# # Reordering the tail prologue: batches 0–5 of the MLP and 0–3 of the router unrolled singly across ScalarE, TensorE and VectorE, with a new MLP output bank map and a later start of the pair turns

A Trainium2 kernel in raw Bass, reviewed for correctness before it was run.

## The reference

~~~python
import numpy as np
import jax
import jax.numpy as jnp
def _softmax(x, axis=-1):
    return jax.nn.softmax(x, axis=axis)
def _gelu(x):
    return jax.nn.gelu(x, approximate=True)
def _silu(x):
    return jax.nn.silu(x)
def _sigmoid(x):
    return jax.nn.sigmoid(x)
def _layernorm(x, axis=-1, eps=1e-05):
    m = jnp.mean(x, axis=axis, keepdims=True)
    v = jnp.var(x, axis=axis, keepdims=True)
    return (x - m) / jnp.sqrt(v + eps)
def _scatter_add(tgt, idx, src, axis=0):
    return tgt.at[idx].add(src)
def _segment_sum(src, seg, n):
    return jax.ops.segment_sum(src, seg, n)
kernel_name = 'mk_adaln_d1_jaxref_r8_c929d4'
def setup_inputs(seed: int=0):
    np.random.seed(seed)
    _w = jnp.asarray
    def _L0_attn_setup():
        import jax, jax.numpy as jnp
        import numpy as np
        import math
        EMBED = 128
        HEADS = 16
        HEAD_DIM = EMBED // HEADS
        HIDDEN = 512
        NUM_BUCKETS = 32
        MAX_DISTANCE = 128
        LN_EPS = 1e-06
        KQ_EPS = 1e-06
        def _rms_norm(xs, weight):
            xf = xs.astype(jnp.float32)
            var = jnp.mean(jnp.square(xf), axis=-1, keepdims=True)
            ys = xs * jax.lax.rsqrt(var + LN_EPS) * weight
            return ys.astype(xs.dtype)
        def _normalize_kq(kq):
            ss = jnp.sum(jnp.square(kq), axis=-1, keepdims=True)
            return kq * jax.lax.rsqrt(ss + KQ_EPS)
        def _rel_position_bucket(rp):
            rp = -jnp.minimum(rp, 0)
            max_exact = NUM_BUCKETS // 2
            is_small = rp < max_exact
            safe = jnp.maximum(rp, 1).astype(jnp.float32)
            large = max_exact + (jnp.log(safe / max_exact) / math.log(MAX_DISTANCE / max_exact) * (NUM_BUCKETS - max_exact)).astype(jnp.int32)
            large = jnp.minimum(large, NUM_BUCKETS - 1)
            return jnp.where(is_small, rp, large)
        key = jax.random.key(seed)
        ks = jax.random.split(key, 8)
        B, S = (2, 256)
        w = 0.02
        return {'x': jax.random.normal(ks[0], (B, S, EMBED), dtype=jnp.float32), 'ln1_w': jnp.ones((EMBED,), jnp.float32), 'Wq': jax.random.normal(ks[1], (EMBED, EMBED), jnp.float32) * w, 'Wk': jax.random.normal(ks[2], (EMBED, EMBED), jnp.float32) * w, 'Wv': jax.random.normal(ks[3], (EMBED, EMBED), jnp.float32) * w, 'rel_bias': jax.random.normal(ks[4], (NUM_BUCKETS, HEADS), jnp.float32) * w, 'scale': jnp.ones((HEADS,), jnp.float32), 'Wo': jax.random.normal(ks[5], (EMBED, EMBED), jnp.float32) * w, 'ln2_w': jnp.ones((EMBED,), jnp.float32), 'W1': jax.random.normal(ks[6], (EMBED, HIDDEN), jnp.float32) * w, 'W2': jax.random.normal(ks[7], (HIDDEN, EMBED), jnp.float32) * w}
    _L0_attn_in = _L0_attn_setup()
    def _L0_ffn_setup():
        import jax, jax.numpy as jnp
        import numpy as np
        E = 32
        K = 4
        H = 128
        I = 96
        ROUTED_SCALING_FACTOR = 1.0
        key = jax.random.key(seed)
        k0, k1, k2, k3, k4, k5 = jax.random.split(key, 6)
        return {'hidden_states': jax.random.normal(k0, (1, 256, H), jnp.float32), 'gate_w': jax.random.normal(k1, (E, H), jnp.float32) * 0.02, 'w1': jax.random.normal(k2, (E, H, I), jnp.float32) * 0.02, 'w3': jax.random.normal(k3, (E, H, I), jnp.float32) * 0.02, 'w2': jax.random.normal(k4, (E, I, H), jnp.float32) * 0.02, 'e_bias': jax.random.normal(k5, (E,), jnp.float32) * 0.02}
    _L0_ffn_in = _L0_ffn_setup()
    _L0_c = _w((lambda *s: np.random.randn(*s).astype(np.float32) * 0.05)(16, 128))
    _L0_wmod = _w((lambda *s: np.random.randn(*s).astype(np.float32) * 0.05)(128, 6 * 128) * 128 ** (-0.5))
    _d = {'L0_attn_x': _L0_attn_in['x'], 'L0_attn_ln1_w': _L0_attn_in['ln1_w'], 'L0_attn_Wq': _L0_attn_in['Wq'], 'L0_attn_Wk': _L0_attn_in['Wk'], 'L0_attn_Wv': _L0_attn_in['Wv'], 'L0_attn_rel_bias': _L0_attn_in['rel_bias'], 'L0_attn_scale': _L0_attn_in['scale'], 'L0_attn_Wo': _L0_attn_in['Wo'], 'L0_attn_ln2_w': _L0_attn_in['ln2_w'], 'L0_attn_W1': _L0_attn_in['W1'], 'L0_attn_W2': _L0_attn_in['W2'], 'L0_ffn_gate_w': _L0_ffn_in['gate_w'], 'L0_ffn_w1': _L0_ffn_in['w1'], 'L0_ffn_w3': _L0_ffn_in['w3'], 'L0_ffn_w2': _L0_ffn_in['w2'], 'L0_ffn_e_bias': _L0_ffn_in['e_bias'], 'L0_c': _L0_c, 'L0_wmod': _L0_wmod}
    _x0 = _d['L0_attn_x']
    _d['L0_attn_x'] = jax.random.normal(jax.random.fold_in(jax.random.key(seed), 1), (16, 256, 128), dtype=_x0.dtype)
    del _x0
    return _d
def reference(L0_attn_x, L0_attn_ln1_w, L0_attn_Wq, L0_attn_Wk, L0_attn_Wv, L0_attn_rel_bias, L0_attn_scale, L0_attn_Wo, L0_attn_ln2_w, L0_attn_W1, L0_attn_W2, L0_ffn_gate_w, L0_ffn_w1, L0_ffn_w3, L0_ffn_w2, L0_ffn_e_bias, L0_c, L0_wmod):
    def _L0_attn_ref(x, ln1_w, Wq, Wk, Wv, rel_bias, scale, Wo, ln2_w, W1, W2):
        import jax, jax.numpy as jnp
        import numpy as np
        import math
        EMBED = 128
        HEADS = 16
        HEAD_DIM = EMBED // HEADS
        HIDDEN = 512
        NUM_BUCKETS = 32
        MAX_DISTANCE = 128
        LN_EPS = 1e-06
        KQ_EPS = 1e-06
        def _rms_norm(xs, weight):
            xf = xs.astype(jnp.float32)
            var = jnp.mean(jnp.square(xf), axis=-1, keepdims=True)
            ys = xs * jax.lax.rsqrt(var + LN_EPS) * weight
            return ys.astype(xs.dtype)
        def _normalize_kq(kq):
            ss = jnp.sum(jnp.square(kq), axis=-1, keepdims=True)
            return kq * jax.lax.rsqrt(ss + KQ_EPS)
        def _rel_position_bucket(rp):
            rp = -jnp.minimum(rp, 0)
            max_exact = NUM_BUCKETS // 2
            is_small = rp < max_exact
            safe = jnp.maximum(rp, 1).astype(jnp.float32)
            large = max_exact + (jnp.log(safe / max_exact) / math.log(MAX_DISTANCE / max_exact) * (NUM_BUCKETS - max_exact)).astype(jnp.int32)
            large = jnp.minimum(large, NUM_BUCKETS - 1)
            return jnp.where(is_small, rp, large)
        B, S, E = x.shape
        xn = _rms_norm(x, ln1_w)
        q = (xn @ Wq).reshape(B, S, HEADS, HEAD_DIM)
        k = (xn @ Wk).reshape(B, S, HEADS, HEAD_DIM)
        v = (xn @ Wv).reshape(B, S, HEADS, HEAD_DIM)
        q = _normalize_kq(q)
        k = _normalize_kq(k)
        pos = jnp.arange(S, dtype=jnp.int32)
        bucket = _rel_position_bucket(pos[None, :] - pos[:, None])
        bias = rel_bias[bucket]
        bias = jnp.transpose(bias, (2, 0, 1))[None]
        attn = jnp.einsum('bqhd,bkhd->bhqk', q, k) + bias
        attn = attn * scale[None, :, None, None]
        causal = pos[None, :] - pos[:, None] < 0
        attn = jnp.where(causal[None, None], attn, -1000000.0)
        attn = jax.nn.softmax(attn, axis=-1)
        y = jnp.einsum('bhqk,bkhd->bqhd', attn, v).reshape(B, S, E)
        y = y @ Wo + x
        z = _rms_norm(y, ln2_w)
        z = jax.nn.relu(z @ W1) @ W2
        return z + y
    def _L0_ffn_ref(hidden_states, gate_w, w1, w3, w2, e_bias):
        import jax, jax.numpy as jnp
        import numpy as np
        E = 32
        K = 4
        H = 128
        I = 96
        ROUTED_SCALING_FACTOR = 1.0
        orig_shape = hidden_states.shape
        x = hidden_states.reshape(-1, orig_shape[-1])
        T = x.shape[0]
        router_logits = x @ gate_w.T
        scores = jax.nn.sigmoid(router_logits.astype(jnp.float32))
        _, topk_ids = jax.lax.top_k(scores + e_bias[None, :], K)
        topk_w = jnp.take_along_axis(scores, topk_ids, axis=1)
        topk_w = topk_w / jnp.sum(topk_w, axis=1, keepdims=True)
        combine = jnp.zeros((T, E), jnp.float32).at[jnp.arange(T)[:, None], topk_ids].add(topk_w)
        g = jnp.einsum('th,ehi->tei', x, w1)
        u = jnp.einsum('th,ehi->tei', x, w3)
        a = jax.nn.silu(g) * u * combine[:, :, None].astype(x.dtype)
        out = jnp.einsum('tei,eih->th', a, w2)
        out = out * ROUTED_SCALING_FACTOR
        return out.reshape(orig_shape)
    x = L0_attn_x
    mod = (_silu(L0_c) @ L0_wmod).reshape(L0_c.shape[0], 6, 1, -1)
    sa, ca, ga, sb, cb, gb = (mod[:, 0], mod[:, 1], mod[:, 2], mod[:, 3], mod[:, 4], mod[:, 5])
    ga = (2 * (ga >= 0) - 1) * jnp.maximum(jnp.abs(ga), 0.25)
    gb = (2 * (gb >= 0) - 1) * jnp.maximum(jnp.abs(gb), 0.25)
    h = _layernorm(x, axis=-1) * (1 + ca) + sa
    x = x + ga * _L0_attn_ref(h, L0_attn_ln1_w, L0_attn_Wq, L0_attn_Wk, L0_attn_Wv, L0_attn_rel_bias, L0_attn_scale, L0_attn_Wo, L0_attn_ln2_w, L0_attn_W1, L0_attn_W2)
    h = _layernorm(x, axis=-1) * (1 + cb) + sb
    x = x + gb * _L0_ffn_ref(h, L0_ffn_gate_w, L0_ffn_w1, L0_ffn_w3, L0_ffn_w2, L0_ffn_e_bias)
    return x
_drawn_inputs = setup_inputs
def setup_inputs(seed=0):
    import zlib
    import numpy as np
    out = dict(_drawn_inputs(seed))
    spreads = {'L0_attn_ln1_w': (1.0, 0.6), 'L0_attn_scale': (1.0, 0.6), 'L0_attn_ln2_w': (1.0, 0.6)}
    factors = {'L0_attn_Wq': 8.0,
     'L0_attn_Wk': 8.0,
     'L0_attn_Wv': 8.0,
     'L0_attn_rel_bias': 8.0,
     'L0_attn_Wo': 8.0,
     'L0_attn_W1': 3.719,
     'L0_attn_W2': 3.129,
     'L0_ffn_gate_w': 8.0,
     'L0_ffn_w1': 8.0,
     'L0_ffn_w3': 8.0,
     'L0_ffn_w2': 8.0,
     'L0_ffn_e_bias': 8.0}
    for name, (base, spread) in spreads.items():
        noise = np.random.default_rng([zlib.crc32(name.encode()), seed]).standard_normal(out[name].shape)
        drawn = base * np.exp(spread * noise) if base else spread * noise
        out[name] = jnp.asarray(drawn.astype(out[name].dtype))
    for name, factor in factors.items():
        out[name] = (out[name] * factor).astype(out[name].dtype)
    return out
~~~

## The kernel before

This version passed the check below.

Parts that the change does not touch are left out, as marked.

~~~python
from contextlib import ExitStack
import math
import numpy as np
import concourse.bass as bass
from concourse import mybir
ALU = mybir.AluOpType
ACT = mybir.ActivationFunctionType
F32 = mybir.dt.float32
BF16 = mybir.dt.bfloat16
I32 = mybir.dt.int32
U32 = mybir.dt.uint32
AX_X = mybir.AxisListType.X
RMAX = bass.bass_isa.ReduceOp.max
P = 128
NB, SEQ, D = 16, 256, 128
TPB = SEQ // P
NT = NB * TPB
H, HD = 16, 8
HID = 512
NBUCKET, MAXDIST = 32, 128
NE, TOPK, INNER = 32, 4, 96
LN_EPS, RMS_EPS, KQ_EPS = 1e-5, 1e-6, 1e-6
MASKED = -1e30
SAFE = 80.0
RL = 3 * P
UNITS = H // 2
HW = SEQ + P
UW = 2 * HW
QH = 4
DW = 144
YROWS = NT * P * TOPK
REGION = NB * SEQ + P
DUMMY = NE * REGION
XTILES = NT * TOPK + NE
XG = 4
SLOTS = 64
LIVES = YROWS // (SLOTS * P)
YGROUP = 4
XSTEPS = XTILES // XG
GROUP = 4
NPAIR = NB // 2
S_A, S_B = 0, 2
PRE, CTX = 4, 6
def bucket_one_hot():
    out = np.zeros((NBUCKET, RL), np.float32)
    exact = NBUCKET // 2
    for d in range(1, SEQ):
        if d < exact:
            n = d
        else:
            big = np.log(np.float32(d) / np.float32(exact)) / np.float32(np.log(MAXDIST / exact))
            n = min(exact + int(np.float32(big * np.float32(NBUCKET - exact))), NBUCKET - 1)
        out[n, d + P - 1] = 1.0
    return out
def build(nc, x, ln1_w, Wq, Wk, Wv, rel_bias, scale, Wo, ln2_w, W1, W2, gate_w, w1, w3, w2, e_bias, c, wmod,
          onehot, out):
    ctx = ExitStack()
    with ctx:
        def sb(name, shape, dt=F32):
            return ctx.enter_context(nc.sbuf_tensor(name, shape, dt))
        def sem(name):
            return ctx.enter_context(nc.semaphore(name))
        def dram(name, shape):
            return nc.dram_tensor(name, shape, F32, kind="Internal").ap()
# ... lines 65 to 79 left out
        w1s = sb("w1s", [P, HID])
        w2s = sb("w2s", [P, HID // P, D])
        ln1 = sb("ln1", [P, 1])
        ln2 = sb("ln2", [P, 1])
# ... lines 84 to 98 left out
        X = sb("X", [P, NT, D])
        YQ = sb("YQ", [P, NT * D + GROUP * TPB * TOPK * DW])
        Y = YQ[:, 0:NT * D].rearrange("p (n d) -> p n d", d=D)
        BIAS = sb("BIAS", [P, UNITS, UW])
# ... lines 103 to 111 left out
        XH = sb("XH", [P, TPB, D])
        hT = [sb(f"hT{i}", [P, SEQ]) for i in range(2)]
        HB = [sb(f"HB{i}", [P, TPB, D]) for i in range(2)]
        ssq = [sb(f"ssq{i}", [P, TPB]) for i in range(2)]
        hsq = sb("hsq", [P, TPB, D])
        QKN = sb("QKN", [P, 2 * TPB * P])
        QKR = sb("QKR", [P, 2 * TPB * P])
        sq = QKR
        RAW = [sb(f"RAW{i}", [P, TPB, 3 * D]) for i in range(2)]
        head_of = sb("head_of", [P, H])
        hmask = sb("hmask", [P, QH])
        QKT = YQ[:, NT * D:]
        QM = [QKT[:, i * (QH + 1) * SEQ:i * (QH + 1) * SEQ + QH * SEQ].rearrange("p (j t) -> p j t", j=QH)
              for i in range(2)]
        KT = [QKT[:, i * (QH + 1) * SEQ + QH * SEQ:(i + 1) * (QH + 1) * SEQ] for i in range(2)]
        V = [sb(f"V{i}", [P, TPB, H, 32]) for i in range(2)]
        NARG = 2 * TPB * H + TPB
# ... lines 129 to 133 left out
        L = [sb(f"L{i}", [P, UW]) for i in range(2)]
        LM = sb("LM", [P, UW])
        PR = [sb(f"PR{i}", [P, UW]) for i in range(4)]
        YT = sb("YT", [P, H // 4, SEQ])
        rden = sb("rden", [P, TPB, H])
        yss = sb("yss", [P, NT])
        YN = sb("YN", [P, TPB, D])
        YNT = sb("YNT", [P, SEQ])
        raw_flat = [RAW[i][:, :, :].rearrange("p t d -> p (t d)") for i in range(2)]
        mT = [raw_flat[i][:, 0:SEQ] for i in range(2)]
        hid = [sb(f"hid{i}", [P, HID // P, SEQ]) for i in range(2)]
        zt = XH
        hid_flat = [hid[i][:, :, :].rearrange("p c t -> p (c t)") for i in range(2)]
        mrow = hid_flat[1][0:NB, 0:6 * D].rearrange("b (m d) -> b m d", m=6)
        mtmp = hid_flat[1][0:NB, 6 * D:8 * D].rearrange("b (m d) -> b m d", m=2)
# ... lines 149 to 151 left out
        ROWS = [f.rearrange("p (t k w) -> p t k w", t=TPB, k=TOPK) for f in h2_flat]
        H2T = [PR[i][:, SEQ:2 * SEQ] for i in range(2)]
        XN = [QKN[:, i * SEQ:(i + 1) * SEQ].rearrange("p (t d) -> p t d", t=TPB) for i in range(2)]
# ... lines 155 to 160 left out
        OH = [sb(f"OH{i}", [P, TPB, TOPK, NE], BF16) for i in range(2)]
        OHT = sb("OHT", [P, TPB, TOPK, NE])
# ... lines 163 to 195 left out
        aa = [QKN[:, 0:XG * INNER], QKR[:, 0:XG * INNER]]
        aT = [hid[1][:, 0:2, :].rearrange("p a b -> p (a b)"), YT[:, 2:4, :].rearrange("p a b -> p (a b)")]
        yidx = sb("yidx", [P, SLOTS + YGROUP], I32)
        tag = [sb(f"tag{i}", [P, XG, 2]) for i in range(4)]
        G = [f[:, i * TPB * TOPK * D:(i + 1) * TPB * TOPK * D].rearrange("p (t k d) -> p t k d", t=TPB, k=TOPK)
# ... lines 201 to 203 left out
        def summed_on_pe(b):
            return b % 3 != 2
        PS = ctx.enter_context(nc.psum_tensor("PS", [P, 8, 512], F32))
        names = """ld_c ld_wm ident_ready ld_x0 ld_x ld_w ld_v ld_b ld_e pool_c pool_s pool_n
# ... lines 208 to 210 left out
            ys_ready yr_ready pool_y xh_ready h_scaled h_ready h_kept xt_done hT_ready qkv_done raw_done sq_done ss_ready rs_done v_ready
            qn_done qkt_done
            qkt_act qkt_dve qk_done l_ready g_max g_in g_dve exp_done pv_done yt_ready o2_done o3_done o4_done
            ynt_ready o5_done y_ready
            c_s m_t m_tev m_hid relu_act w1_scaled m_z z_done
            m_s rt_s rg_s r_t r_tev r_lg r_bk r_th r_mask r_rank ln_ready xn_ready  pos_ready
             cnt_pe zero_ready zero_done  x_rows0 x_rows1 x_rows2 x_rows3  tv_pe tv_ready t_ready tw_pe tw_ready
            xt_pe xt_ev gu_pe sg_act a_dve at_pe at_act y_pe y_ev xg_ev yz yst0 yst1 yst2 yst3 pad_ready pad_done settled
             acc_s sum_s acc_ready ost0 ost1 ost2 ost3 ks_pe scat0 scat1 scat2 scat3 h2_copies""".split()
        names += [f"g_rows{i}" for i in range(len(G))] + [f"g_free{i}" for i in range(len(G))]
        s = {n: sem(n) for n in names}
        block = ctx.enter_context(nc.Block())
        def at(b, *batches):
            return isinstance(b, int) and b in batches
        def bank(b, n=512, m=0):
            return PS[:, b, m:m + n]
        def pair_of(b, n):
            return [(b, n), (b + 1, n + 1)]
        ROW_BANKS = (0, 4)
        pairs = [pair_of(2 * k, 2 * (k % 2)) for k in range(NPAIR)]
        def all_turns(eng, turn, entered=False):
            def pair(k):
                return pairs[k] if 0 <= k < NPAIR else []
            def one(k):
                turn(pair(k), pair(k - 1), pair(k - 2) if k > 2 else [], pair(k + 1), k, (k - 1) // 2)
            for k in range(3 if entered else 2, NPAIR + 2):
                one(k)
        def settle(eng):
            eng.sem_inc(s["settled"], 1)
        class Steps:
            def __init__(self, eng, name, start=0, alone=False):
                self.eng, self.sem, self.n, self.at, self.alone = eng, s[name], start, 0, alone
            def __call__(self, ins):
                ins.then_inc(self.sem, 1)
                self.n += 1
                return ins
            def wait(self):
                self.eng.wait_ge(self.sem, self.at + self.n)
                if self.alone:
                    settle(self.eng)
        def rsqrt(eng, step, y, a, t1, t2):
            root = math.sqrt(0.375)
            step(eng.tensor_scalar(y.bitcast(I32), a.bitcast(I32), -0.5, float(0x5f3759df), ALU.mult, ALU.add))
            step.wait()
            step(eng.tensor_tensor(t1, y, y, ALU.mult))
            step.wait()
            step(eng.scalar_tensor_tensor(t2, t1, root, a, ALU.mult, ALU.mult))
            step.wait()
            step(eng.scalar_tensor_tensor(t1, t2, -1.25 / root, t2, ALU.add, ALU.mult))
            step.wait()
            step(eng.scalar_tensor_tensor(y, t1, 1.875, y, ALU.add, ALU.mult))
# ... lines 262 to 265 left out
            step.wait()
            return step(eng.scalar_tensor_tensor(y, t2, 1.5, y, ALU.add, ALU.mult))
        def mean_var(dve, step, r, mean=mean, var=var, tmp=rstd, st1=st1, st2=st2):
            step.wait()
# ... lines 270 to 277 left out
        def load_many(engine, table, at, top, n=8):
            return nc.values_load_multi_w_load_instructions(
                table[:, bass.ds(at, n)], engines=[engine], min_val=0, max_val=top,
                skip_runtime_bounds_check_because="every entry is clamped where the table is made")[1]
# ... lines 282 to 285 left out
        def tok(buf, b, t=0, n=1):
            return buf[:, bass.ds(b * TPB + t, n), :]
        def tok1(buf, b, t):
            return tok(buf, b, t).rearrange("p a d -> p (a d)")
        @block.sync
        def _(sp):
# ... lines 292 to 306 left out
            def rows_of_mod(first, n):
                return bass.AP(mod_rows.tensor, first * 6 * D, [[0, P], [6 * D, n], [1, 2 * D]])
            sp.dma_start(moda[:, 0:4, :, :].rearrange("p b m d -> p b (m d)"), rows_of_mod(0, 4)).then_inc(s["ld_moda0"], 16)
            sp.wait_ge(s["wr_dist"], 16)
# ... lines 311 to 330 left out
            for dst, src in (*((wo[g * QH * HD:(g + 1) * QH * HD, :], Wo.rearrange("(c g d) n -> g c d n", c=QH, g=QH)[g])
                               for g in range(QH)),
                             (w1s[:, :], W1), (w2s[:, :, :], W2.rearrange("(c p) d -> p c d", p=P)),
                             (ln2[:, :], ln2_w.rearrange("(p a) -> p a", a=1)),
                             (ebias[:, :], e_bias.rearrange("(a e) -> a e", a=1).to_broadcast([P, NE])),
# ... lines 336 to 355 left out
            def rows_at(i):
                return load_many(mybir.EngineType.SP, rows_of, i * XG, DUMMY)
            def load_pair(rows, buf):
                for j in range(2 * XG):
# ... lines 360 to 383 left out
        def _(pool):
# ... lines 385 to 421 left out
            STEPS_N = 15
# ... lines 423 to 449 left out
            def norms(b, hb=None, par=None):
# ... lines 451 to 462 left out
                for i in range(3):
                    step.wait()
                    step(pool.tensor_tensor(nt1[:, :], rs[:, :], rs[:, :], ALU.mult))
                    if hb is not None and i == 0:
                        scale_h(hb, par)
                    step.wait()
                    step(pool.tensor_tensor(nt2[:, :], nt1[:, :], arg[:, :], ALU.mult))
                    if hb is not None and i == 1:
                        shift_h(hb, par)
                    step.wait()
                    step(pool.tensor_scalar(nt1[:, :], nt2[:, :], -0.5, 1.5, ALU.mult, ALU.add))
                    if hb is not None and i == 2:
                        keep_h(hb, par)
                    step.wait()
# ... lines 477 to 514 left out
            def sequence(b, par, left=NB):
# ... lines 516 to 521 left out
                if left >= 2:
                    squares(b + 2, par)
                    if left >= 4:
                        pool.wait_ge(s["hT_ready"], b + 3)
                        settle(pool)
                        norms(b + 2, b + 4, par)
                    else:
                        norms(b + 2)
                row_max(b, range(4, UNITS))
# ... lines 531 to 584 left out
        def _(act):
# ... lines 586 to 615 left out
            def context(b, half):
                act.wait_ge(s["pv_done"], b * 4 + 2 * half + 2 + 2)
                if half == 0 and not at(b, 0):
                    act.wait_ge(s["o2_done"], b)
                v = bank(CTX + half).rearrange("p (g t) -> p g t", t=SEQ)
# ... lines 621 to 623 left out
            def yn_T(b):
                act.wait_ge(s["o4_done"], b + 1)
                act.activation(YNT[:, :], bank(CTX + 1, SEQ), ACT.Copy).then_inc(s["ynt_ready"], 1)
            def y_squares(b, dust):
                act.wait_ge(s["y_ready"], b + 1)
                for t in range(TPB):
                    c_ = b * TPB + t
                    last = act.activation(dust[:, t * D:(t + 1) * D], tok1(Y, b, t), ACT.Square, accum_out=yss[:, c_:c_ + 1])
                last.then_inc(s["ys_ready"], 1)
            def sequence(b, par, first=False, left=NB):
# ... lines 634 to 651 left out
                elif left >= 1:
                    for i in range(2):
                        y_squares(4 - 2 * left + i, hid_flat[i])
                exp(b, 7)
            act.wait_ge(s["mt_pe"], 1)
# ... lines 657 to 671 left out
            for left in range(4, -1, -1):
                sequence(NB - 1 - left, left % 2 ^ 1, left=left)
            def m_evac(b, n):
                act.wait_ge(s["m_t"], b + 1)
                act.activation(mT[n % 2], bank(0, SEQ), ACT.Copy).then_inc(s["m_tev"], 1)
            def relu(b, n):
                act.wait_ge(s["m_hid"], b + 1)
                act.activation(hid[n % 2][:, :, :].rearrange("p (a c) t -> p a (c t)", a=2), PS[:, 1:3, :],
                               ACT.Relu).then_inc(s["relu_act"], 1)
            def normal(b, n, k):
                act.wait_ge(s["ln_ready"], k + 1)
                for t in range(TPB):
# ... lines 684 to 691 left out
            def scored(b, n, used):
# ... lines 693 to 695 left out
                act.activation(th[n % 2][:, :, :].rearrange("p t e -> p (t e)"), bank(5, TPB * NE),
                               ACT.Tanh, scale=0.5).then_inc(s["r_th"], 1)
            def routed(b, n, used):
                modulated(b, n)
                scored(b, n, used)
            def copies(b, n, at_=4):
                act.wait_ge(s["r_bk"], b + 1)
                act.activation(ROWS[n][:, :, :, 0:D], bank(at_, SEQ).rearrange("p (t d) -> p t d", t=TPB).unsqueeze(2)
                               .to_broadcast([P, TPB, TOPK, D]), ACT.Copy)
                act.activation(ROWS[n][:, :, :, D + 1], place_no[:, bass.ds(b * TPB * TOPK, TPB * TOPK)]
                               .rearrange("p (t k) -> p t k", t=TPB), ACT.Copy).then_inc(s["h2_copies"], 1)
            dust = [m[:, :, :].rearrange("p t d -> p (t d)") for m in (hsq, HB[0])]
            def turn(products, rows, places, nxt, k, used):
                for i, batch in enumerate(products):
                    m_evac(*batch)
                    if i == 0:
                        for b, n in products:
                            y_squares(b, dust[n % 2])
                    elif not places:
                        for row in rows:
                            normal(*row, k)
                    relu(*batch)
                if places or not products:
                    for batch in rows:
                        normal(*batch, k)
                for i, batch in enumerate(rows):
                    modulated(*batch, ROW_BANKS[i])
                for i, batch in enumerate(rows):
                    scored(*batch, used)
                    copies(*batch, ROW_BANKS[i])
            m_evac(0, 0)
            context(NB - 1, 1)
            relu(0, 0)
            yn_T(NB - 1)
            m_evac(1, 1)
            normal(0, 0, 0)
            relu(1, 1)
            routed(0, 0, 0)
            copies(0, 0)
            m_evac(2, 2)
            relu(2, 2)
            m_evac(3, 3)
            normal(1, 1, 1)
            routed(1, 1, 0)
            relu(3, 3)
            copies(1, 1)
            all_turns(act, turn)
            def silu(i, par):
                act.wait_ge(s["gu_pe"], i + 1)
                act.wait_ge(s["a_dve"], i + 1)
                act.activation(sg[par].rearrange("p (a b i) -> p a b i", a=2, b=2),
                               PS[:, 2 + 2 * par:4 + 2 * par, 0:4 * INNER]
                               .rearrange("p a (b g i) -> p a b g i", b=2, g=2)[:, :, :, 0, :],
                               ACT.Silu).then_inc(s["sg_act"], 1)
            def a_T(i, par):
                act.wait_ge(s["at_pe"], i + 1)
                act.wait_ge(s["y_pe"], i + 1)
                act.activation(aT[par][0:INNER, :], PS[0:INNER, 2 + 2 * par, :], ACT.Copy).then_inc(s["at_act"], 1)
            act.sem_inc(s["at_act"], 2)
            def rows_ev(i, par):
                act.wait_ge(s["xt_pe"], i + 1)
                act.activation(xgT[par], bank(par), ACT.Copy).then_inc(s["xg_ev"], 1)
            def clear(n):
                if n < SLOTS // XG * LIVES:
                    m = n * XG % SLOTS
                    if n == NT // XG:
                        for j in range(GROUP):
                            act.wait_ge(s[f"scat{j}"], 16 * NT * TOPK // GROUP)
                    if n >= SLOTS // XG and m % 16 == 0:
                        act.wait_ge(s[f"yst{m // 16}"], 16 * 16)
                    act.activation(YQ[:, m * D:(m + XG) * D], zero[:, :].to_broadcast([P, XG * D]), ACT.Copy)
# ... lines 767 to 770 left out
            def step(i):
# ... lines 772 to 776 left out
                clear(i + 2)
            act.wait_ge(s["z_done"], NB + 1)
            clear(0)
            clear(1)
# ... lines 781 to 792 left out
        def _(pe):
# ... lines 794 to 856 left out
            def products(b, par, g, h_done=None):
                pe.wait_ge(s["exp_done"], b * UNITS + 2 * g + 2 + 2)
                if g == 0:
                    pe.wait_ge(s["v_ready"], b + 1)
                    pe.wait_ge(s["hT_ready"], h_done)
                    if not at(b, 0):
                        pe.wait_ge(s["yt_ready"], 2 * b - 1)
                if g == 2 and not at(b, 0):
                    pe.wait_ge(s["y_ready"], b)
                dst = bank(CTX + g // 2, SEQ, (g % 2) * SEQ)
# ... lines 867 to 896 left out
            def sequence(b, par, first=False, left=NB):
# ... lines 898 to 901 left out
                pair(b, par, 1)
                products(b, par, 0, b + 3 if left >= 2 else NB)
                if left >= 1:
                    qk_T(b + 1, b + 3 if left >= 2 else NB)
                pair(b, par, 2)
                products(b, par, 1)
                if not first:
                    ctx_T(b - 1, b + 2 if left >= 1 else NB)
                pair(b, par, 3)
                if not first:
# ... lines 912 to 916 left out
                if left >= 1:
                    pair(b + 1, 1 - par, 0)
                products(b, par, 2)
            h_T(0, 0)
            qkv(0, 0)
            h_T(1, 1)
            qkv(1, 1)
            h_T(2, 0)
            qk_T(0, 2)
            pair(0, 0, 0)
            sequence(0, 0, first=True)
            pe.wait_ge(s["ld_v"], 16 * 9)
            with pe.Fori(0, 5) as two:
                b = two * 2 + 1
                sequence(b, 1)
                sequence(b + 1, 0)
            for left in range(4, -1, -1):
                sequence(NB - 1 - left, left % 2 ^ 1, left=left)
            def m_transposes(b, n):
                pe.wait_ge(s["y_ready"], b + 1)
                if b % 2 == 0 and b >= 4:
                    pe.wait_ge(s["h2_copies"], b - 3)
                for t in range(TPB):
                    last = pe.transpose(bank(0, P, t * P), tok1(Y, b, t), ident[:, :])
                last.then_inc(s["m_t"], 1)
            def hidden(b, n):
                pe.wait_ge(s["m_tev"], b + 1)
                for ch in range(HID // P):
                    last = pe.matmul(bank(1 + ch // 2, SEQ, (ch % 2) * SEQ), w1s[:, ch * P:(ch + 1) * P],
                                     mT[n % 2], start=True, stop=True)
                last.then_inc(s["m_hid"], 1)
            def mlp_out(b, n):
                pe.wait_ge(s["relu_act"], b + 1)
                if at(b, 1):
                    pe.wait_ge(s["y_ready"], NB)
                elif not at(b, 0):
                    pe.wait_ge(s["z_done"], b)
                for t in range(TPB):
                    for ch in range(HID // P):
                        last = pe.matmul(bank(3 + 4 * (n % 2), P, t * P), hid[n % 2][:, ch, t * P:(t + 1) * P], w2s[:, ch, :],
                                         start=(ch == 0), stop=(ch == HID // P - 1))
                last.then_inc(s["m_z"], 1)
            def row_transposes(b, n, copied, at_=4):
                pe.wait_ge(s["xn_ready"], b + 1)
                if copied > 0:
                    pe.wait_ge(s["h2_copies"], copied)
                for t in range(TPB):
                    last = pe.transpose(bank(at_, P, t * P), XN[n % 2][:, t, :], ident[:, :])
                last.then_inc(s["r_t"], 1)
            def scores(b, n, at_=4):
                pe.wait_ge(s["r_tev"], b + 1)
                if b > 0:
                    pe.wait_ge(s["r_th"], b)
                for t in range(TPB):
                    last = pe.matmul(bank(5, NE, t * NE), H2T[n % 2][:, t * P:(t + 1) * P], gateT[:, :],
                                     start=True, stop=True)
                last.then_inc(s["r_lg"], 1)
                for t in range(TPB):
                    last = pe.transpose(bank(at_, P, t * P), H2T[n % 2][:, t * P:(t + 1) * P], ident[:, :])
                last.then_inc(s["r_bk"], 1)
            def logits(b, n):
                row_transposes(b, n, b)
                scores(b, n)
            def count(at, left, right, start=False):
                for k in range(TOPK):
                    last = pe.matmul(bank(6, NE, at * NE), left[:, :], right[:, k, :], start=start and k == 0, stop=True,
                                     skip_group_check=True)
                return last
            def all_before(n):
                count(0, rest, OH[n % 2][:, 0, :, :])
                return count(0, onesb, OH[n % 2][:, 1, :, :])
            def ranks(b, n):
                pe.wait_ge(s["r_mask"], b + 1)
                if not at(b, 0):
                    all_before(n + 1)
                    count(1, rest, OH[(n + 1) % 2][:, 1, :, :])
                count(0, tri, OH[n % 2][:, 0, :, :], start=at(b, 0))
                count(1, onesb, OH[n % 2][:, 0, :, :])
                count(1, tri, OH[n % 2][:, 1, :, :]).then_inc(s["r_rank"], 1)
            def turn(products, rows, places, nxt, k, used):
                if products:
                    m_transposes(*products[0])
                if places:
                    ranks(*places[0])
                if products:
                    hidden(*products[0])
                    m_transposes(*products[1])
                    mlp_out(*products[0])
                if products:
                    hidden(*products[1])
                    mlp_out(*products[1])
                for i, (b, n) in enumerate(rows):
                    row_transposes(b, n, b - 1, ROW_BANKS[i])
                if places:
                    ranks(*places[1])
                for i, batch in enumerate(rows):
                    scores(*batch, ROW_BANKS[i])
            pe.wait_ge(s["l_ready"], NB * UNITS + 1)
            m_transposes(0, 0)
            products(NB - 1, 1, 3)
            pe.wait_ge(s["l_ready"], NB * UNITS + 2)
            pe.wait_ge(s["w1_scaled"], 1)
            hidden(0, 0)
            ctx_T(NB - 1)
            mlp_out(0, 0)
            yn_T(NB - 1)
            y_out(NB - 1)
            m_transposes(1, 1)
            hidden(1, 1)
            logits(0, 0)
            mlp_out(1, 1)
            ranks(0, 0)
            m_transposes(2, 2)
            hidden(2, 2)
            mlp_out(2, 2)
            m_transposes(3, 3)
            hidden(3, 3)
            logits(1, 1)
            mlp_out(3, 3)
            ranks(1, 1)
            all_turns(pe, turn)
            pe.wait_ge(s["pos_ready"], NB)
            all_before(NB - 1).then_inc(s["cnt_pe"], 1)
            pe.wait_ge(s["tv_ready"], 1)
            for j in range(4):
                last = pe.matmul(PS[0:1, 1, j * P:(j + 1) * P], tv[:, j:j + 1], ident[:, :], start=True, stop=True)
            last.then_inc(s["tv_pe"], 1)
            pe.wait_ge(s["tv_ready"], 2)
            for j in range(3):
                last = pe.matmul(PS[0:1, 0, j * P:(j + 1) * P], tv[:, 4 + j:5 + j], ident[:, :], start=True, stop=True)
            last.then_inc(s["tw_pe"], 1)
            pe.wait_ge(s["t_ready"], 1)
            pe.wait_ge(s["tw_ready"], 1)
            pe.wait_ge(s["ld_e"], 32)
            e_of = treg[0:1, 0:2, :].rearrange("p a b -> p (a b)")
            w2f = w2e[:, :, :].rearrange("i e d -> i (e d)")
            def rows_T(i, buf, turn):
                pe.wait_ge(s[f"x_rows{buf}"], 16 * XG * (turn + 1))
                for j in range(XG):
                    last = pe.transpose(bank(buf % 2, P, j * P), xg[buf][:, j, 0:P], ident[:, :])
                last.then_inc(s["xt_pe"], 1)
# ... lines 1058 to 1081 left out
            def experts(i, n):
                return load_many(mybir.EngineType.PE, e_of, i * XG, NE - 1, n * XG)
            def eight_steps(i, turn, now=None, ahead=None, left=XSTEPS):
                first = now is not None
                if first:
                    behind = []
                else:
                    ahead = experts(i + 1, 1)
                    behind = experts(i - 1, 1)
                    now = experts(i, 1)
                for n in range(8):
# ... lines 1093 to 1097 left out
                    a_T(m, par)
                    if not first or n > 0:
                        down(m - 1, 1 - par, behind)
                    behind, now = now, ahead
                    if left >= n + 2 and n < 7:
                        ahead = experts(m + 2, 1)
            begin, ahead = experts(0, 1), experts(1, 1)
# ... lines 1105 to 1129 left out
        def _(dve):
            st = Steps(dve, "dve_s")
            dve.sem_inc(s["l_ready"], 2)
            dve.sem_inc(s["z_done"], 1)
            dve.sem_inc(s["xt_ev"], 2)
            dve.sem_inc(s["a_dve"], 2)
# ... lines 1136 to 1184 left out
            def plus_bias(b, u):
                dve.wait_ge(s["qk_done"], b * UNITS + u + 1)
                dve.wait_ge(s["exp_done"], b * UNITS + u + 1)
                at = S_A if u % 2 == 0 else S_B
                return dve.tensor_tensor(L[u % 2][:, :].rearrange("p (j w) -> p j w", j=2), PS[:, at:at + 2, 0:HW],
                                         BIAS[:, u, :].rearrange("p (j w) -> p j w", j=2), ALU.add)
            def add_guarded(b, u):
# ... lines 1192 to 1194 left out
                v = L[u % 2][:, :].rearrange("p (j w) -> p j w", j=2)
                dve.tensor_tensor(m[:, :, P:SEQ], m[:, :, P:SEQ], m[:, :, SEQ:], ALU.max).then_inc(s["g_dve"], 1)
                dve.wait_ge(s["g_dve"], b * UNITS + u + 1)
                dve.tensor_tensor(v[:, :, 0:SEQ], v[:, :, 0:SEQ], m[:, :, 0:SEQ], ALU.subtract)
# ... lines 1199 to 1263 left out
            cc = mrow[:, 1:5:3, :]
            st(dve.scalar_tensor_tensor(mtmp[:, :, :], gg, -1.0, gg, ALU.mult, ALU.max))
            st.wait()
            st(dve.tensor_scalar(mtmp[:, :, :], mtmp[:, :, :], 0.25, None, ALU.max))
            st(dve.tensor_scalar(gg, gg, 0.0, 2.0, ALU.is_ge, ALU.mult))
            st(dve.tensor_scalar(cc, cc, 1.0, None, ALU.add))
# ... lines 1270 to 1289 left out
            dve.wait_ge(s["dr_dve"], 2)
            st(dve.tensor_reduce(flagf[0:H, 0:1], drow[:, P:], AX_X, ALU.max, apply_absolute_value=True))
            st(dve.scalar_tensor_tensor(flagf[0:H, 1:2], scol[:, :], -1.0, scol[:, :], ALU.mult, ALU.max))
            st.wait()
            st(dve.tensor_tensor(flagf[0:H, 2:3], flagf[0:H, 0:1], flagf[0:H, 1:2], ALU.add))
# ... lines 1295 to 1300 left out
            st.wait()
            st(dve.tensor_reduce(flagf[0:1, 3:4], nt2[0:1, 0:32], AX_X, ALU.max))
            st.wait()
            st(dve.tensor_scalar(flagf[0:1, 3:4], flagf[0:1, 3:4], SAFE, -1.0, ALU.is_le, ALU.mult))
# ... lines 1305 to 1329 left out
            dve.wait_ge(s["ld_v"], 16 * 9)
            dve.tensor_scalar(w1s[:, :], w1s[:, :], ln2[:, 0:1], None, ALU.mult).then_inc(s["w1_scaled"], 1)
            with dve.Fori(0, 5) as two:
                b = two * 2 + 1
                sequence(b, 1)
                sequence(b + 1, 0)
            for left in range(4, -1, -1):
                sequence(NB - 1 - left, left % 2 ^ 1, left=left)
            normalize(NB - 1)
            dve.wait_ge(s["ld_mod"], 16)
            dve.wait_ge(s["h_scaled"], NB)
            dve.wait_ge(s["yr_ready"], 1)
            STEPS_M, STEPS_R, STEPS_G = 4, 11, 15
            def mlp_out(b, n, j):
                step = Steps(dve, "m_s")
                step.at = b * STEPS_M
                dve.wait_ge(s["m_z"], b + 1)
                for t in range(TPB):
                    c_ = b * TPB + t
                    root = rstd[:, c_:c_ + 1] if b < GROUP else rstd_g[:, 2 * TPB + j * TPB + t:2 * TPB + j * TPB + t + 1]
                    last = dve.scalar_tensor_tensor(zt[:, t, :], bank(3 + 4 * (n % 2), P, t * P), root,
                                                    tok1(Y, b, t), ALU.mult, ALU.add)
                last.then_inc(s["z_done"], 1)
                dve.wait_ge(s["z_done"], b + 1 + 1)
                step(dve.tensor_tensor(zt[:, :, :], zt[:, :, :], modb[:, bass.ds(b, 1), 0, :].to_broadcast([P, TPB, D]),
                                       ALU.mult))
                step.wait()
                step(dve.tensor_tensor(tok(X, b, 0, TPB), tok(X, b, 0, TPB), zt[:, :, :], ALU.add))
                step.wait()
                for t in range(TPB):
                    step(dve.bn_stats(stats[:, j * TPB + t, :], tok1(X, b, t)))
                step.wait()
                assert step.n == STEPS_M, step.n
            def group_stats(g, first, n, nxt=()):
                r = slice(first, first + n)
                both = slice(first, 4 * TPB) if nxt else r
                step = Steps(dve, "rg_s")
                step.at = g * STEPS_G
                mean_var(dve, step, r, mean_g, var_g, tg[0], tg[1], tg[2])
                step.wait()
                if nxt:
# ... lines 1371 to 1381 left out
            oht = OHT[:, :, :, :].rearrange("p t k e -> p (t k) e")
            def pick(b, j):
                step = Steps(dve, "rt_s")
                step.at = b * STEPS_R
# ... lines 1386 to 1390 left out
                for t in range(TPB):
                    last = dve.max(top[:, t, :], sel[:, t, :])
                step(last)
                step.wait()
# ... lines 1395 to 1417 left out
                assert step.n == STEPS_R - 2, step.n
            def place(b, j):
                step = Steps(dve, "rt_s", start=STEPS_R - 2)
                step.at = b * STEPS_R
                dve.wait_ge(s["r_rank"], b + 1)
                step(dve.tensor_tensor(OHT[:, :, :, :], OH[j % 2][:, :, :, :],
                                       bank(6, TPB * NE).rearrange("p (t e) -> p t e", t=TPB).unsqueeze(2)
                                       .to_broadcast([P, TPB, TOPK, NE]), ALU.mult))
                step.wait()
                step(dve.tensor_reduce(rk[:, :], oht, AX_X, ALU.add))
                step.wait()
                dve.scalar_tensor_tensor(posi[j][:, :], ids, float(REGION), rk[:, :], ALU.mult, ALU.add
                                         ).then_inc(s["pos_ready"], 1)
                assert step.n == STEPS_R, step.n
            def turn(products, rows, places, nxt, k, used):
                for i in range(2):
                    if places and i == 0:
                        pick(*places[0])
                        place(*places[0])
                    if rows:
                        mlp_out(*rows[i], i)
                if rows:
                    group_stats(k, 0, 2 * TPB, pairs[k] if k < NPAIR else ())
                if places:
                    pick(*places[1])
                    place(*places[1])
            mlp_out(0, 0, 0)
            group_stats(0, 0, TPB)
            y_rows(NB - 1)
            pick(0, 0)
            place(0, 0)
            mlp_out(1, 1, 1)
            group_stats(1, TPB, TPB)
            mlp_out(2, 2, 0)
            pick(1, 1)
            place(1, 1)
            mlp_out(3, 3, 1)
            group_stats(2, 0, 2 * TPB, pairs[2])
            all_turns(dve, turn, entered=True)
            dve.wait_ge(s["cnt_pe"], 1)
            st(dve.tensor_copy(cnt[:, :], bank(6, NE)))
            st.wait()
            dve.scalar_tensor_tensor(pads[:, :], iota_e[0:1, :], float(REGION), cnt[0:1, :], ALU.mult, ALU.add
                                     ).then_inc(s["pad_ready"], 1)
            st(dve.tensor_tensor_scan(ends[:, :], onesf[:, :], cnt[:, :], 0.0, ALU.mult, ALU.add))
            st.wait()
            for j in range(2):
                last = dve.tensor_scalar(endi[:, j, :], ends[:, :], float(j * (P - 1)), None, ALU.add)
            st(last)
            st.wait()
            st(dve.tensor_scalar(endi[:, :, :], endi[:, :, :], 7, None, ALU.logical_shift_right))
            st.wait()
            st(dve.tensor_copy(edge[:, :, :], endi[:, :, :]))
            st.wait()
            st(dve.tensor_tensor(part[:, :], edge[:, 1, :], edge[:, 0, :], ALU.subtract))
            st.wait()
            st(dve.tensor_tensor_scan(upto[:, :], onesf[:, :], part[:, :], 0.0, ALU.mult, ALU.add))
            st(dve.scalar_tensor_tensor(lead[:, :], part[:, :], float(-P), cnt[:, :], ALU.mult, ALU.subtract))
# ... lines 1476 to 1556 left out
            for b in range(NB):
                r, o = b % len(G), acc[b % 4]
                if summed_on_pe(b):
# ... lines 1560 to 1563 left out
                    dve.wait_ge(s["acc_s"], n)
                else:
                    g = G[r]
                    dve.wait_ge(s[f"g_rows{r}"], 16 * (b // len(G) + 1))
# ... lines 1568 to 1577 left out
NAMES = ["x", "ln1_w", "Wq", "Wk", "Wv", "rel_bias", "scale", "Wo", "ln2_w", "W1", "W2", "gate_w", "w1", "w3", "w2",
         "e_bias", "c", "wmod"]
def kernel(L0_attn_x, L0_attn_ln1_w, L0_attn_Wq, L0_attn_Wk, L0_attn_Wv, L0_attn_rel_bias, L0_attn_scale,
# ... lines 1581 to 1589 left out
    for name, value in zip(NAMES + ["onehot"], values):
        a = np.ascontiguousarray(value)
        arrays[f"in_{name}"] = a
        args.append(nc.dram_tensor(f"in_{name}", a.shape, mybir.dt.from_np(a.dtype), kind="ExternalInput").ap())
    out = nc.dram_tensor("out", (NB, SEQ, D), F32, kind="ExternalOutput").ap()
    build(nc, *args, out)
    r = run_bass_kernel_spmd(nc, [arrays], core_ids=[0])
    return r.results[0]["out"]
~~~

## The change

The change deepens the hand-unrolled prologue of the phase after attention. Batches 0 to 5 now go through the MLP, and 0 to 3 through normalisation and routing, one at a time in a tighter interleave, so that TensorE starts the next batch's transposes and hidden layer while the last attention batch drains. The MLP output moves to a `z_bank` map that keeps batches 0 and 1 off the bank attention still holds, and the wait for the last attention output moves to batch 2. The pair turns then start at k=3 on TensorE and ScalarE and at k=4 on VectorE.

~~~diff
--- before.py
+++ after.py
@@ -227,14 +227,16 @@
         def pair_of(b, n):
             return [(b, n), (b + 1, n + 1)]
         ROW_BANKS = (0, 4)
         pairs = [pair_of(2 * k, 2 * (k % 2)) for k in range(NPAIR)]
+        def z_bank(b):
+            return 3 if b == 0 or b % 2 == 1 else 7
         def all_turns(eng, turn, entered=False):
             def pair(k):
                 return pairs[k] if 0 <= k < NPAIR else []
             def one(k):
                 turn(pair(k), pair(k - 1), pair(k - 2) if k > 2 else [], pair(k + 1), k, (k - 1) // 2)
-            for k in range(3 if entered else 2, NPAIR + 2):
+            for k in range(4 if entered else 3, NPAIR + 2):
                 one(k)
         def settle(eng):
             eng.sem_inc(s["settled"], 1)
         class Steps:
@@ -722,24 +724,32 @@
                     modulated(*batch, ROW_BANKS[i])
                 for i, batch in enumerate(rows):
                     scored(*batch, used)
                     copies(*batch, ROW_BANKS[i])
+            def single(b, n):
+                normal(b, n, b)
+                routed(b, n, 0)
+                copies(b, n)
             m_evac(0, 0)
             context(NB - 1, 1)
             relu(0, 0)
+            m_evac(1, 1)
             yn_T(NB - 1)
-            m_evac(1, 1)
-            normal(0, 0, 0)
             relu(1, 1)
-            routed(0, 0, 0)
-            copies(0, 0)
             m_evac(2, 2)
+            single(0, 0)
             relu(2, 2)
             m_evac(3, 3)
-            normal(1, 1, 1)
-            routed(1, 1, 0)
             relu(3, 3)
-            copies(1, 1)
+            single(1, 1)
+            for i in range(2):
+                y_squares(4 + i, dust[i])
+            m_evac(4, 0)
+            relu(4, 0)
+            single(2, 2)
+            m_evac(5, 1)
+            relu(5, 1)
+            single(3, 3)
             all_turns(act, turn)
             def silu(i, par):
                 act.wait_ge(s["gu_pe"], i + 1)
                 act.wait_ge(s["a_dve"], i + 1)
@@ -933,9 +943,9 @@
             for left in range(4, -1, -1):
                 sequence(NB - 1 - left, left % 2 ^ 1, left=left)
             def m_transposes(b, n):
                 pe.wait_ge(s["y_ready"], b + 1)
-                if b % 2 == 0 and b >= 4:
+                if b % 2 == 0 and b >= 6:
                     pe.wait_ge(s["h2_copies"], b - 3)
                 for t in range(TPB):
                     last = pe.transpose(bank(0, P, t * P), tok1(Y, b, t), ident[:, :])
                 last.then_inc(s["m_t"], 1)
@@ -946,15 +956,15 @@
                                      mT[n % 2], start=True, stop=True)
                 last.then_inc(s["m_hid"], 1)
             def mlp_out(b, n):
                 pe.wait_ge(s["relu_act"], b + 1)
-                if at(b, 1):
+                if at(b, 2):
                     pe.wait_ge(s["y_ready"], NB)
                 elif not at(b, 0):
-                    pe.wait_ge(s["z_done"], b)
+                    pe.wait_ge(s["z_done"], max(b, 2))
                 for t in range(TPB):
                     for ch in range(HID // P):
-                        last = pe.matmul(bank(3 + 4 * (n % 2), P, t * P), hid[n % 2][:, ch, t * P:(t + 1) * P], w2s[:, ch, :],
+                        last = pe.matmul(bank(z_bank(b), P, t * P), hid[n % 2][:, ch, t * P:(t + 1) * P], w2s[:, ch, :],
                                          start=(ch == 0), stop=(ch == HID // P - 1))
                 last.then_inc(s["m_z"], 1)
             def row_transposes(b, n, copied, at_=4):
                 pe.wait_ge(s["xn_ready"], b + 1)
@@ -995,20 +1005,22 @@
                 count(1, tri, OH[n % 2][:, 1, :, :]).then_inc(s["r_rank"], 1)
             def turn(products, rows, places, nxt, k, used):
                 if products:
                     m_transposes(*products[0])
-                if places:
+                if k > 3:
                     ranks(*places[0])
                 if products:
                     hidden(*products[0])
                     m_transposes(*products[1])
                     mlp_out(*products[0])
+                if k == 3:
+                    ranks(*places[1])
                 if products:
                     hidden(*products[1])
                     mlp_out(*products[1])
                 for i, (b, n) in enumerate(rows):
                     row_transposes(b, n, b - 1, ROW_BANKS[i])
-                if places:
+                if k > 3:
                     ranks(*places[1])
                 for i, batch in enumerate(rows):
                     scores(*batch, ROW_BANKS[i])
             pe.wait_ge(s["l_ready"], NB * UNITS + 1)
@@ -1017,24 +1029,33 @@
             pe.wait_ge(s["l_ready"], NB * UNITS + 2)
             pe.wait_ge(s["w1_scaled"], 1)
             hidden(0, 0)
             ctx_T(NB - 1)
+            m_transposes(1, 1)
             mlp_out(0, 0)
             yn_T(NB - 1)
+            hidden(1, 1)
             y_out(NB - 1)
-            m_transposes(1, 1)
-            hidden(1, 1)
+            m_transposes(2, 2)
+            mlp_out(1, 1)
             logits(0, 0)
-            mlp_out(1, 1)
+            hidden(2, 2)
             ranks(0, 0)
-            m_transposes(2, 2)
-            hidden(2, 2)
+            m_transposes(3, 3)
             mlp_out(2, 2)
-            m_transposes(3, 3)
             hidden(3, 3)
             logits(1, 1)
             mlp_out(3, 3)
             ranks(1, 1)
+            m_transposes(4, 0)
+            hidden(4, 0)
+            logits(2, 2)
+            mlp_out(4, 0)
+            m_transposes(5, 1)
+            hidden(5, 1)
+            ranks(2, 2)
+            mlp_out(5, 1)
+            logits(3, 3)
             all_turns(pe, turn)
             pe.wait_ge(s["pos_ready"], NB)
             all_before(NB - 1).then_inc(s["cnt_pe"], 1)
             pe.wait_ge(s["tv_ready"], 1)
@@ -1346,9 +1367,9 @@
                 dve.wait_ge(s["m_z"], b + 1)
                 for t in range(TPB):
                     c_ = b * TPB + t
                     root = rstd[:, c_:c_ + 1] if b < GROUP else rstd_g[:, 2 * TPB + j * TPB + t:2 * TPB + j * TPB + t + 1]
-                    last = dve.scalar_tensor_tensor(zt[:, t, :], bank(3 + 4 * (n % 2), P, t * P), root,
+                    last = dve.scalar_tensor_tensor(zt[:, t, :], bank(z_bank(b), P, t * P), root,
                                                     tok1(Y, b, t), ALU.mult, ALU.add)
                 last.then_inc(s["z_done"], 1)
                 dve.wait_ge(s["z_done"], b + 1 + 1)
                 step(dve.tensor_tensor(zt[:, :, :], zt[:, :, :], modb[:, bass.ds(b, 1), 0, :].to_broadcast([P, TPB, D]),
@@ -1436,24 +1457,32 @@
                         place(*places[0])
                     if rows:
                         mlp_out(*rows[i], i)
                 if rows:
-                    group_stats(k, 0, 2 * TPB, pairs[k] if k < NPAIR else ())
+                    group_stats(k + 1, 0, 2 * TPB, pairs[k] if k < NPAIR else ())
                 if places:
                     pick(*places[1])
                     place(*places[1])
             mlp_out(0, 0, 0)
             group_stats(0, 0, TPB)
             y_rows(NB - 1)
+            mlp_out(1, 1, 1)
             pick(0, 0)
             place(0, 0)
-            mlp_out(1, 1, 1)
             group_stats(1, TPB, TPB)
             mlp_out(2, 2, 0)
             pick(1, 1)
             place(1, 1)
+            group_stats(2, 0, TPB)
             mlp_out(3, 3, 1)
-            group_stats(2, 0, 2 * TPB, pairs[2])
+            pick(2, 2)
+            place(2, 2)
+            group_stats(3, TPB, TPB, pairs[2])
+            mlp_out(4, 0, 0)
+            mlp_out(5, 1, 1)
+            pick(3, 3)
+            place(3, 3)
+            group_stats(4, 0, 2 * TPB, pairs[3])
             all_turns(dve, turn, entered=True)
             dve.wait_ge(s["cnt_pe"], 1)
             st(dve.tensor_copy(cnt[:, :], bank(6, NE)))
             st.wait()
~~~

## The check

The check is the build for the chip, then a run in the instruction-level simulator with its race detector on. The run must end, and the outputs must be finite and agree with the reference within bounds. The ways it can end:

A. it passes
B. a data race: two accesses to the same memory (SBUF, PSUM or DRAM) that nothing orders, a PSUM bank conflict among them
C. a semaphore race: a wait that different increments can meet, or an increment or clear that is not ordered with a wait and can change what the wait sees
D. deadlock or hang: instructions wait on each other for ever, whether the build finds the cycle, the simulator stops, or the run times out
E. NaN or inf turns up in an output or on the way
F. wrong values: finite, but they differ from the reference by more than the check allows
G. a read of memory that was never written or still holds another tile's data, or an access out of bounds
H. the build refuses the kernel: no space, an operand or instruction that the hardware rules do not allow, or a check of the builder such as low-precision accumulation
I. the chip stops the program with an error

## The review, before the run

**ln_ready, VectorE to ScalarE (highest risk).** `group_stats` publishes the layernorm statistics. ScalarE's `normal(b, n, k)` consumes them after `act.wait_ge(s["ln_ready"], k + 1)`.

In the old version, the calls were g=0 (batch 0), g=1 (batch 1), g=2 (batches 2, 3), then g=k in turn k. Turn k therefore needed k+1 increments, and the wait was exact.

The new prologue makes five calls: g=0, 1, 2, 3 for batches 0 to 3, and `group_stats(4, 0, 2 * TPB, pairs[3])` for batches 4 and 5. The VectorE turn was renumbered to `group_stats(k + 1, ...)`. `single` passes `b`, so its waits of 1 to 4 are right.

ScalarE's `turn` still calls `normal(*batch, k)`. At k=3 the rows are batches 4 and 5, and the wait is for 4. That value is reached by `group_stats(3, TPB, TPB, pairs[2])`, which belongs to batch 3. The value needed is 5.

**Does another chain cover that gap?** At k=3 ScalarE reaches `normal` after `relu(7, 3)`. That needs TensorE's `hidden(7)`, which follows `ranks(3, 3)`, which waits for `r_mask` 4 from `pick(3, 3)`.
- `pick(3, 3)` follows `mlp_out(4)` and `mlp_out(5)` on VectorE, so X for batches 4 and 5 is ordered.
- `group_stats(4)` comes after `place(3, 3)`, which itself waits for that same `ranks(3, 3)`.
- From there VectorE runs `place` and then 15 small statistics steps, while TensorE runs `hidden(7)` and ScalarE runs `relu(7)`. Nothing joins them before `normal(4)` reads statistics slots 0 and 1.

ScalarE's read and VectorE's write of those columns are unordered. At k=4 it is worse. The wait is for 5, while batches 6 and 7 need 6. The chain through `hidden(9)` only reaches `z_done` 8, the PSUM read of batch 6, so even the X addition of batches 6 and 7 is not covered.

**z_bank.** Bank 3 serves 0, 1, 3, 5 and so on; bank 7 serves 2, 4, 6. `z_done` starts at 1, so `max(b, 2)` means batch b-2 was read, and for b=1 it means batch 0 was read. Bank 7's first use, batch 2, waits for `y_ready` NB. Safe.

**Banks 0 and 4.** `m_transposes` is always preceded by a `hidden` that waited for the previous `m_tev`. Batches 0 to 3 use bank 4 and wait for `h2_copies` b. At k=3, batch 4 uses bank 0, and batch 5 uses bank 4 after `h2_copies` 4. Skipping the `m_transposes` wait for b=4 is right, since no row used bank 0 before. Safe.

**Banks 1, 2 and hid.** Each `hidden(b)` follows `mlp_out(b-1)`, which waited for `relu_act` b. Safe.

**Bank 6 and OH.** `pick(b)` comes after `place(b-1)`, and ranks run 0, 1, 2 in the prologue, then 3 at `k == 3`. `ranks(0)` waits for `pick(0)`, which follows `y_rows(NB - 1)`. Safe.

**Root statistics.** `y_squares` for 4 and 5 precede `group_stats(3, ..., pairs[2])`, and those for 6 and 7 are issued in turn 3 before `group_stats(4)` needs them. Slots 0–1 and 2–3 are rewritten only after an `r_th` that ScalarE raises behind the previous batch's `normal` on those slots was seen. Safe.

**Deadlock.** Following all three prologues and turn 3, each wait has its producer earlier: `ranks(2)` after `pick(2)`, `logits(3)` after `group_stats(3)`, `place(3)` after the k=3 rank. No cycle found.

**Shapes and numerics.** Operands are unchanged apart from the bank index and the column slices in `group_stats`, and every touched slot has been written before, so stale reads would be finite.

The least trusted place is `normal(*batch, k)` in ScalarE's `turn`. Its wait did not follow the extra `group_stats` call. The race detector should report ScalarE's read of the statistics against VectorE's write at k=3.

A 3%, B 86%, C 2%, D 2%, E 1%, F 4%, G 1%, H 1%, I 0%.

Forecast: B.

## The result

The version failed with a data race.

~~~text
RaceCondition: Single-core race (core 0)
WRITE(rstd_g) without proper synchronization with prior op READ(rstd_g) which is Activation instruction #383, but this WRITE is only synchronized with Activation instructions through #380.
Prior Instruction I-2776 : ACT Activation wait:S[ln_ready]>=4 out=[dt.float32@QKN_set:[[512, 128], [1, 128]]] in=[dt.float32@X_set+1024:[[4096, 128], [1, 128]], dt.float32@nmr_g_set:[[8, 128], [1, 1]], dt.float32@rstd_g_set:[[8, 128], [1, 1]], 0] func=ActivationFunctionType.Identity 
Current Instruction I-9133 : DVE TensorScalarPtr wait:S[rg_s]>=67 out=[dt.int32@rstd_g_set:[[8, 128], [1, 8]]] in=[dt.int32@var_g_set:[[8, 128], [1, 8]], -0.5, 1597463007] op0=AluOpType.mult reverse0=False op1=AluOpType.add reverse1=False apply_transpose=False is_tensor_scalar_addr=False is_scalar_tensor_tensor=False is_tensor_tensor_scan=False negate_second_output=False  update:S[rg_s]++1
~~~

## The repair

A later version passed the same check. Against the failing version:

~~~diff
--- before.py
+++ after.py
@@ -709,23 +709,23 @@
             dust = [m[:, :, :].rearrange("p t d -> p (t d)") for m in (hsq, HB[0])]
             def turn(products, rows, places, nxt, k, used):
                 for i, batch in enumerate(products):
                     m_evac(*batch)
                     if i == 0:
                         for b, n in products:
                             y_squares(b, dust[n % 2])
                     elif not places:
                         for row in rows:
-                            normal(*row, k)
+                            normal(*row, k + 1)
                     relu(*batch)
                 if places or not products:
                     for batch in rows:
-                        normal(*batch, k)
+                        normal(*batch, k + 1)
                 for i, batch in enumerate(rows):
                     modulated(*batch, ROW_BANKS[i])
                 for i, batch in enumerate(rows):
                     scored(*batch, used)
                     copies(*batch, ROW_BANKS[i])
             def single(b, n):
                 normal(b, n, b)
                 routed(b, n, 0)
                 copies(b, n)
~~~

## Which parts matter

Each of these was run through the same check:

- only the part of the repair at lines 718 to 718 (from `normal(*row, k)`) of the failing version: failed with a data race, as before
- only the part of the repair at lines 722 to 722 (from `normal(*batch, k)`) of the failing version: passed the check

## Why

**The fault.** VectorE publishes the layernorm statistics in `group_stats`. ScalarE reads them in `normal(b, n, k)` after `act.wait_ge(s["ln_ready"], k + 1)`. The increment itself is in lines left out. One per call fits the earlier version, which passed.

In the earlier version the calls were `group_stats(0, ...)`, `(1, ...)`, `(2, ...)`, then `group_stats(k, ...)` in turn k. Turn k therefore needed k+1 increments.

The change makes five calls in the prologue, 0 to 4, and renumbers the VectorE turn to `group_stats(k + 1, ...)`. ScalarE's turn still calls `normal(*batch, k)`, so its wait is one too small in every turn that has rows.

**The message, counted out.**
- The read waits for `ln_ready` >= 4. It writes the start of `QKN`, which is `XN[0]`, so the batch is even. Batch 3, whose wait is also 4, would use `XN[1]`. `X_set+1024` is 8 × 128 elements, the first tile of batch 4. This is `normal(4, 0, 3)` in turn k=3.
- The write waits for `rg_s` >= 67. With `STEPS_G` = 15, that is 4 × 15 + 7, so it belongs to `group_stats(4, 0, 2 * TPB, pairs[3])`. Its eight columns are `slice(0, 4 * TPB)`. The constant 1597463007 is 0x5f3759df, so it is the first step of `rsqrt`.
- The write is ordered behind ScalarE only through #380. In turn 3 the ScalarE order is `relu(6)`, `m_evac(7)`, `relu(7)`, `normal(4)`. Counting back from #383 makes #380 `relu(6)`, if the numbers are consecutive. The code agrees: TensorE's `mlp_out(6)` waits for `relu(6)`, `ranks(3, 3)` follows it, `place(3, 3)` waits for that rank, and `group_stats(4)` comes after.

After `ranks(3, 3)` the paths split. TensorE's `hidden(7)` releases `relu(7)` and then `normal(4)`. VectorE runs `place(3, 3)` and then the statistics. Nothing joins them, because `ln_ready` had already reached 4 with batch 3's statistics.

The tool lists the read as the prior operation. At that point columns 0 and 1 of `rstd_g` last held batch 2's values: `group_stats(2, 0, TPB)` wrote them, and `group_stats(3, TPB, TPB, pairs[2])` covers only columns 2 to 7.

**The repair.** The line that works is the second one, `normal(*batch, k + 1)`, after `if places or not products:`. Turn k now waits for k+2. Turn 3 waits for 5, the fifth prologue call. Turn 8, the last with rows, waits for 10: five prologue calls plus one in each of turns 4 to 8. The wait is exact again, so no turn waits for a value that never comes. This is a cure, since each read now follows the write it needs.

The other line, `normal(*row, k + 1)`, has no effect. It sits under `elif not places:` inside the loop over `products`. ScalarE's turns now start at k=3, where `pair(k - 2)` is never empty, so the branch is never entered. The runs of parts agree: this line alone left the race, and the other line alone passed.

**Not settled.** The tool message shows one race, so nothing was reported on later turns. By the code they are short by one as well, and at k=4 the addition into `X` for batches 6 and 7 is not ordered either. No output values were shown.

## On a chip

By the code it could do harm on a chip: if ScalarE arrives first, it normalises batch 4 with statistics left from batch 2, giving finite wrong values and, from anything shown, no error. The Trainium skill's page "Trainium Architecture — The Big Picture" says that engines run in parallel and synchronise only through semaphores, and that unsynchronised access to the same memory is a real hazard. No chip run was shown.

## The review in hindsight

The review forecast B and named the cause, the buffers, the engines and the turn. The deciding step was counting the calls of `group_stats` on VectorE against the argument on ScalarE: five prologue calls, while `normal(*batch, k)` still waited for 4 at k=3.

The second step mattered as much. It asked whether another chain covers the gap, and found that `hidden(7)` and `place(3, 3)` both hang from `ranks(3, 3)` and then part. When only one set of increments can meet it, a wait that is one short is harmless if other edges order the access, and this is what showed that none did.

It also pointed to the live call of `normal` and not to the one under `elif not places:`, which is never reached. The tool's step count of 67 and its #380 fit the chain that the review traced. No real flaw shows in the parts that the run tests.

## What to carry to other kernels

When a prologue is unrolled further, recount every semaphore whose threshold comes from the turn number. An extra producer call before the loop that does not stand in for a turn's own call shifts all later thresholds, and both sides must shift together. For a wait that is too small, follow the remaining edges from the last common point of the two engines before calling it a race or safe. When the first turn changes, also check which branches of the turn can still run, since editing a dead one repairs nothing.
